# Re-ordering the steady-state schedule on all compute engines, with score and residual helpers split into smaller steps

A Trainium2 kernel in raw Bass, reviewed for correctness before it was run.

## The reference

~~~python
import numpy as np
import jax
import jax.numpy as jnp
def _softmax(x, axis=-1):
    return jax.nn.softmax(x, axis=axis)
def _gelu(x):
    return jax.nn.gelu(x, approximate=True)
def _silu(x):
    return jax.nn.silu(x)
def _sigmoid(x):
    return jax.nn.sigmoid(x)
def _layernorm(x, axis=-1, eps=1e-05):
    m = jnp.mean(x, axis=axis, keepdims=True)
    v = jnp.var(x, axis=axis, keepdims=True)
    return (x - m) / jnp.sqrt(v + eps)
def _scatter_add(tgt, idx, src, axis=0):
    return tgt.at[idx].add(src)
def _segment_sum(src, seg, n):
    return jax.ops.segment_sum(src, seg, n)
kernel_name = 'mk_xattn_ffn_d1_seqx_r4_dc8fda'
def setup_inputs(seed: int=0):
    np.random.seed(seed)
    _w = jnp.asarray
    def _rec_inputs():
        import jax
        import jax.numpy as jnp
        _rk = jax.random.key(seed)
        x = 7.22e-05 + 1 * jax.random.normal(jax.random.fold_in(_rk, 1), (16, 512, 256), jnp.float32)
        _lenS = 512 - jax.random.randint(jax.random.fold_in(_rk, 7), (16,), 0, max(1, 512 // 4) + 1, jnp.int32)
        _lenS2 = 64 - jax.random.randint(jax.random.fold_in(_rk, 8), (16,), 0, max(1, 64 // 4) + 1, jnp.int32)
        _ctx_1024P = jax.random.normal(jax.random.fold_in(_rk, 11), (16, 16, 256), jnp.float32)
        _ctx_1024c = jax.random.dirichlet(jax.random.fold_in(_rk, 511), 0.3 * jnp.ones((16,), jnp.float32), (16, 64))
        _ctx_1024t = jnp.einsum('bsk,bkd->bsd', _ctx_1024c, _ctx_1024P)
        _ctx_1024t = _ctx_1024t * jax.lax.rsqrt(jnp.mean(jnp.square(_ctx_1024t)) + 1e-12) * 0.953939
        ctx_1024 = 4.13588e-05 + 0.999923 * (_ctx_1024t + 0.3 * jax.random.normal(jax.random.fold_in(_rk, 611), (16, 64, 256), jnp.float32))
        _validS = jnp.arange(512)[None, :] < _lenS[:, None]
        _validS2 = jnp.arange(64)[None, :] < _lenS2[:, None]
        _causal = jnp.tril(jnp.ones((512, 512), dtype=bool))
        mask_SxS2_bk1 = jnp.broadcast_to(_validS2[0:1, :], (512, 64))
        return (x, ctx_1024, mask_SxS2_bk1)
    x, ctx_1024, mask_SxS2_bk1 = _rec_inputs()
    def _L0_xattn_setup():
        import jax, jax.numpy as jnp
        import numpy as np
        B, S, D, H = (4, 512, 256, 16)
        HD = D // H
        key = jax.random.key(seed)
        ks = jax.random.split(key, 16)
        inv = 1.0 / np.sqrt(D)
        inv_hd = 1.0 / np.sqrt(D)
        inp = {'query': jax.random.normal(ks[0], (B, S, D), jnp.float32), 'key': jax.random.normal(ks[1], (B, S, D), jnp.float32), 'value': jax.random.normal(ks[2], (B, S, D), jnp.float32), 'mask': jnp.triu(jnp.ones((S, S), jnp.bool_), k=1), 'Wq': jax.random.normal(ks[3], (D, D), jnp.float32) * inv, 'Wk': jax.random.normal(ks[4], (D, D), jnp.float32) * inv, 'Wv': jax.random.normal(ks[5], (D, D), jnp.float32) * inv, 'wq_h': jax.random.normal(ks[6], (D, HD), jnp.float32) * inv_hd, 'bq_h': jax.random.normal(ks[7], (HD,), jnp.float32) * inv_hd, 'wk_h': jax.random.normal(ks[8], (D, HD), jnp.float32) * inv_hd, 'bk_h': jax.random.normal(ks[9], (HD,), jnp.float32) * inv_hd, 'wv_h': jax.random.normal(ks[10], (D, HD), jnp.float32) * inv_hd, 'bv_h': jax.random.normal(ks[11], (HD,), jnp.float32) * inv_hd, 'Wo': jax.random.normal(ks[12], (D, D), jnp.float32) * inv}
        return inp
    _L0_xattn_all = _L0_xattn_setup()
    _L0_xattn_in = {k: v for k, v in _L0_xattn_all.items() if k in ('Wq', 'Wk', 'Wv', 'wq_h', 'bq_h', 'wk_h', 'bk_h', 'wv_h', 'bv_h', 'Wo')}
    del _L0_xattn_all
    def _L0_ffn_setup():
        import jax, jax.numpy as jnp
        import numpy as np
        def _binarize(w):
            alpha = jax.lax.stop_gradient(jnp.mean(jnp.abs(w), axis=1, keepdims=True))
            bw = alpha * jnp.sign(w)
            return w + jax.lax.stop_gradient(bw - w)
        key = jax.random.key(seed)
        k1, k2, k3, k4, k5 = jax.random.split(key, 5)
        D, H = (256, 1024)
        x = jax.random.normal(k1, (64, 196, D), dtype=jnp.float32)
        w1 = jax.random.normal(k2, (H, D), dtype=jnp.float32) * 0.02
        b1 = jax.random.normal(k3, (H,), dtype=jnp.float32) * 0.02
        w2 = jax.random.normal(k4, (D, H), dtype=jnp.float32) * 0.02
        b2 = jax.random.normal(k5, (D,), dtype=jnp.float32) * 0.02
        return {'x': x, 'w1': w1, 'b1': b1, 'w2': w2, 'b2': b2}
    _L0_ffn_all = _L0_ffn_setup()
    _L0_ffn_in = {k: v for k, v in _L0_ffn_all.items() if k in ('w1', 'b1', 'w2', 'b2')}
    del _L0_ffn_all
    return {'x': x, 'ctx_1024': ctx_1024, 'mask_SxS2_bk1': mask_SxS2_bk1, 'L0_xattn_Wq': _L0_xattn_in['Wq'], 'L0_xattn_Wk': _L0_xattn_in['Wk'], 'L0_xattn_Wv': _L0_xattn_in['Wv'], 'L0_xattn_wq_h': _L0_xattn_in['wq_h'], 'L0_xattn_bq_h': _L0_xattn_in['bq_h'], 'L0_xattn_wk_h': _L0_xattn_in['wk_h'], 'L0_xattn_bk_h': _L0_xattn_in['bk_h'], 'L0_xattn_wv_h': _L0_xattn_in['wv_h'], 'L0_xattn_bv_h': _L0_xattn_in['bv_h'], 'L0_xattn_Wo': _L0_xattn_in['Wo'], 'L0_ffn_w1': _L0_ffn_in['w1'], 'L0_ffn_b1': _L0_ffn_in['b1'], 'L0_ffn_w2': _L0_ffn_in['w2'], 'L0_ffn_b2': _L0_ffn_in['b2']}
def reference(x, ctx_1024, mask_SxS2_bk1, L0_xattn_Wq, L0_xattn_Wk, L0_xattn_Wv, L0_xattn_wq_h, L0_xattn_bq_h, L0_xattn_wk_h, L0_xattn_bk_h, L0_xattn_wv_h, L0_xattn_bv_h, L0_xattn_Wo, L0_ffn_w1, L0_ffn_b1, L0_ffn_w2, L0_ffn_b2):
    import jax
    import jax.numpy as jnp
    def _L0_xattn_ref(query, key, value, mask, Wq, Wk, Wv, wq_h, bq_h, wk_h, bk_h, wv_h, bv_h, Wo):
        import jax, jax.numpy as jnp
        import numpy as np
        B, S, D, H = (4, 512, 256, 16)
        HD = D // H
        q = jnp.einsum('bsd,de->bse', query, Wq)
        k = jnp.einsum('bsd,de->bse', key, Wk)
        v = jnp.einsum('bsd,de->bse', value, Wv)
        qh = jnp.einsum('bsd,dh->bsh', q, wq_h) + bq_h
        kh = jnp.einsum('bsd,dh->bsh', k, wk_h) + bk_h
        vh = jnp.einsum('bsd,dh->bsh', v, wv_h) + bv_h
        scores = jnp.einsum('bsh,bth->bst', qh, kh) / jnp.sqrt(jnp.float32(HD))
        scores = jnp.where(mask, jnp.float32(-1000000000.0), scores)
        attn = jax.nn.softmax(scores, axis=-1)
        out_h = jnp.einsum('bst,bth->bsh', attn, vh)
        out = jnp.tile(out_h, (1, 1, H))
        return jnp.einsum('bsd,de->bse', out, Wo)
    def _L0_ffn_ref(x, w1, b1, w2, b2):
        import jax, jax.numpy as jnp
        import numpy as np
        def _binarize(w):
            alpha = jax.lax.stop_gradient(jnp.mean(jnp.abs(w), axis=1, keepdims=True))
            bw = alpha * jnp.sign(w)
            return w + jax.lax.stop_gradient(bw - w)
        bw1 = _binarize(w1)
        h = jnp.einsum('bsd,hd->bsh', x, bw1) + b1
        h = jax.nn.gelu(h, approximate=False)
        bw2 = _binarize(w2)
        out = jnp.einsum('bsh,dh->bsd', h, bw2) + b2
        return out
    x = x + _L0_xattn_ref(_layernorm(x, axis=-1), ctx_1024, ctx_1024, mask_SxS2_bk1, L0_xattn_Wq, L0_xattn_Wk, L0_xattn_Wv, L0_xattn_wq_h, L0_xattn_bq_h, L0_xattn_wk_h, L0_xattn_bk_h, L0_xattn_wv_h, L0_xattn_bv_h, L0_xattn_Wo)
    x = x + _L0_ffn_ref(_layernorm(x, axis=-1), L0_ffn_w1, L0_ffn_b1, L0_ffn_w2, L0_ffn_b2)
    return x
_drawn_inputs = setup_inputs
def setup_inputs(seed=0):
    import zlib
    import numpy as np
    out = dict(_drawn_inputs(seed))
    spreads = {}
    factors = {'L0_xattn_bq_h': 3.185, 'L0_xattn_bk_h': 8.0, 'L0_ffn_b1': 8.0, 'L0_ffn_b2': 3.518}
    for name, (base, spread) in spreads.items():
        noise = np.random.default_rng([zlib.crc32(name.encode()), seed]).standard_normal(out[name].shape)
        drawn = base * np.exp(spread * noise) if base else spread * noise
        out[name] = jnp.asarray(drawn.astype(out[name].dtype))
    for name, factor in factors.items():
        out[name] = (out[name] * factor).astype(out[name].dtype)
    return out
~~~

## The kernel before

This version passed the check below.

Parts that the change does not touch are left out, as marked.

~~~python
from contextlib import ExitStack
import concourse.bass as bass
from concourse import mybir
ALU = mybir.AluOpType
ACT = mybir.ActivationFunctionType
AX = mybir.AxisListType
F32 = mybir.dt.float32
F16 = mybir.dt.float16
BF16 = mybir.dt.bfloat16
U32 = mybir.dt.uint32
U8 = mybir.dt.uint8
P = 128
EPS = 1e-5
MASKED = -1000000000.0
X_SCALE = 2048.0
H_TOP = 2.0 ** 14
E_SCALE = 2.0 ** 15
MV_TOP = 2.0 ** 10
LEAST_BOUND = 1e-20
def xattn_ffn_kernel(nc, x, ctx_in, mask, Wq, Wk, Wv, wq_h, bq_h, wk_h, bk_h, wv_h, bv_h, Wo,
                     w1, b1, w2, b2, out):
    B, S, D = x.shape
    SK = ctx_in.shape[1]
    HD = wq_h.shape[1]
    H = w1.shape[0]
    T = S // P
    KD = D // P
    C = H // P
    Q = C // 2
    KT = B * SK // P
    HALF = 512
    NH = B * SK // HALF
    PAIRS = B // 2
    SCORE_SCALE = float(HD) ** -0.5
    V_AT = 32
# ... lines 36 to 38 left out
    with ExitStack() as stack:
        def sb(name, shape, dt=F32):
            return stack.enter_context(nc.sbuf_tensor(name, shape, dt))
        def sem(name):
            return stack.enter_context(nc.semaphore(name))
# ... lines 44 to 105 left out
        magnitudes = sb("magnitudes", [P, C * D], BF16)
        x_in = [sb(f"x_in{n}", [P, T, D]) for n in range(2)]
        x_res = [ctx_sb[:, n * T:(n + 1) * T, :] for n in range(2)]
        st_raw = [[sb(f"st_raw{n}{m}", [P, T, 6]) for m in range(2)] for n in range(2)]
# ... lines 110 to 124 left out
        eT = sb("eT", [P, 2, T, P], F16)
        x1 = [sb(f"x1{n}", [P, T, D]) for n in range(2)]
        x1b = [sb(f"x1b{n}", [P, T, D]) for n in range(2)]
        x_hi = [sb(f"x_hi{n}", [P, KD, S], F16) for n in range(2)]
# ... lines 129 to 132 left out
        psY = [stack.enter_context(nc.psum_tensor(f"psY{n}", [P, 2, 512], F32)) for n in range(2)]
        psZ = [stack.enter_context(nc.psum_tensor(f"psZ{n}", [P, 512], F32)) for n in range(2)]
        psW = [stack.enter_context(nc.psum_tensor(f"psW{n}", [P, 512], F32)) for n in range(2)]
        Y = [psY[n // 2][:, n % 2, :] for n in range(4)]
        Z = [ps[:, :] for ps in psZ]
        W = [ps[:, :] for ps in psW]
# ... lines 139 to 179 left out
        c_copied = sem("c_copied")
        V_copied = sem("V_copied")
        magnitudes1 = sem("magnitudes1")
        magnitudes2 = sem("magnitudes2")
# ... lines 184 to 237 left out
        def wait(eng, s, v):
            if not isinstance(v, int) or v > 0:
                eng.wait_ge(s, v)
        def wait_apart(eng, s, v):
            if not isinstance(v, int) or v > 0:
                eng.wait_ge(s, v)
                eng.sem_inc(wait_carrier, 1)
        def has(i, par):
            return not isinstance(i, int) or 0 <= 2 * i + par < B
        def pipeline(eng, pair):
            pair(0)
# ... lines 249 to 257 left out
        def _(sp):
            def rows(w):
                return w.rearrange("(k p) n -> p k n", p=P)
            def load_x(i, par):
                wait(sp, normed[0], val(i, par - 2, 1, 1))
                sp.dma_start(x_in[par % 2][:, :, :], x_v[i * 2 + par, :, :, :]) \
                  .then_inc(x_loaded[par % 2], 16)
            def load_res(i, par):
# ... lines 266 to 292 left out
            def pair(i):
                for par in (2, 3):
                    if has(i, par):
                        load_res(i, par)
                for par in (4, 5):
                    if has(i, par):
                        load_x(i, par)
                if has(i, 0):
                    if has(i, -1):
                        store(i, -1)
                    store(i, 0)
# ... lines 304 to 313 left out
        def _(pool):
# ... lines 315 to 329 left out
            pool.wait_ge(gaps_zeroed, 3)
            def norm(i, par, n, src):
                wait_apart(pool, stats[n], val(i, par, 1, 1))
                nc.gpsimd.tensor_scalar(vare[n][:, :], st[n][par % 2][:, :, 1], 1.0, EPS, ALU.mult, ALU.add) \
# ... lines 334 to 360 left out
            def add_b2(i, par):
# ... lines 362 to 364 left out
                for j in range(T):
                    last = nc.gpsimd.tensor_tensor(x1b[n][:, j, :], x1[n][:, j, :], b2_bc[:, :],
                                                   ALU.add)
                last.then_inc(x1b_ready, 1)
            def add_residual(i, par, tiles=range(T), scaled=2):
                n = par % 2
                wait(pool, x1b_ready, val(i, par, 1, 1))
                wait_apart(pool, z_scaled, val(i, par, 2, scaled))
                for j in tiles:
                    last = nc.gpsimd.tensor_tensor(z_sb[n][:, j, :], z_sb[n][:, j, :],
                                                   x1b[n][:, j, :], ALU.add)
                last.then_inc(out_ready, 1)
            norm(0, 0, 0, x_in[0])
            norm(0, 1, 0, x_in[1])
            shift(0, 0)
            shift(0, 1)
            scale_sums(0, 0)
            scale_sums(0, 1)
            norm(0, 0, 1, x1[0])
            norm(0, 2, 0, x_in[0])
            norm(0, 3, 0, x_in[1])
            norm(0, 1, 1, x1[1])
            pool.wait_ge(loaded["b2"], 16)
            add_b2(0, 0)
            def pair(i):
                if has(i, 2):
                    shift(i, 2)
                if has(i, 0):
                    if has(i, -1):
                        add_residual(i, -1)
                    if has(i, 2):
                        shift(i, 3)
                    add_b2(i, 1)
                    if has(i, 2):
                        scale_sums(i, 2)
                        scale_sums(i, 3)
                    if has(i, 4):
                        norm(i, 4, 0, x_in[0])
                        norm(i, 5, 0, x_in[1])
                    if has(i, 2):
                        norm(i, 2, 1, x1[0])
                    add_residual(i, 0)
                    if has(i, 2):
                        norm(i, 3, 1, x1[1])
                        add_b2(i, 2)
                else:
                    add_residual(i, -1, tiles=range(2), scaled=1)
            pipeline(pool, pair)
        @block.scalar
        def _(act):
            act.dma_start(kh_sb[:, :, :], wk_h.rearrange("(k p) h -> p k h", p=P)).then_inc(loaded["kq_heads"], 16)
            act.dma_start(qh_sb[:, :, :], wq_h.rearrange("(k p) h -> p k h", p=P)).then_inc(loaded["kq_heads"], 16)
            act.dma_start(vh_sb[:, :, :], wv_h.rearrange("(k p) h -> p k h", p=P)).then_inc(loaded["v_head"], 16)
            for dst, src in ((bk_col[:, :], bk_h), (bv_col[V_AT:, :], bv_h), (bq_col[:, :], bq_h)):
                act.dma_start(dst, src.rearrange("(p a) -> p a", a=1)).then_inc(loaded["biases"], 16)
            def copy_xT(i, par, banks):
                m = par % 2
                wait(act, scored, val(i, par - 2, 1, 1))
                for n, k in enumerate(reversed(range(KD))):
                    wait(act, x_turned, val(i, par, KD, n + 1))
                    nc.scalar.activation(xT_hi[m][:, k, :], banks[k], ACT.Copy,
                                         scale=X_SCALE).then_inc(xT_hi_copied, 1)
            def copy_x1T(i, par):
                m = par % 2
                for n, k in enumerate(reversed(range(KD))):
                    wait(act, x1_turned, val(i, par, KD, n + 1))
                    nc.scalar.activation(x_hi[m][:, k, :], W[k], ACT.Copy,
                                         scale=X_SCALE).then_inc(hi_copied, 1)
            def exp(i, par):
                m = par % 2
                wait(act, e_summed, val(i, par - 2, 1, 1))
                wait(act, e_split, val(i, par - 2, 1, 1))
                wait(act, sc_shifted, val(i, par, 1, 1))
                nc.scalar.activation(e_sb[m][:, :, :], sc[m][:, :, :], ACT.Exp).then_inc(exped, 1)
            def round_e(i, par):
                m = par % 2
                wait(act, e_turned, val(i, par - 2, 1, 1))
                wait(act, exped, val(i, par, 1, 1))
                nc.scalar.activation(e_hl[m][:, :, 0, :], e_sb[m][:, :, :], ACT.Copy,
                                     scale=E_SCALE).then_inc(e_hi_done, 1)
            def copy_eT(i):
                wait(act, attended, val(i, -1, 2, 2))
                wait(act, e_turned, val(i, 1, 1, 1))
                nc.scalar.activation(eT[:, :, :, :].rearrange("p b j t -> p (b j t)"),
                                     psW[0][:, :].bitcast(F16), ACT.Copy).then_inc(eT_copied, 1)
            def gelu(i, par, c):
                wait(act, y_ready, val(i, par, C, c + 1))
                y = psY[c // 2 % 2][:, c % 2, :]
                nc.scalar.activation(y, y, ACT.Gelu, bias=b1_col[:, c:c + 1],
                                     scale=alpha1x[:, c:c + 1]).then_inc(gelu_done, 1)
            def round_h(i, par, q):
                wait(act, z_added, val(i, par - 1, Q, q + 1))
                wait(act, gelu_done, val(i, par, C, 2 * q + 2))
                nc.scalar.activation(h_hi[q][:, :, :], psY[q % 2][:, :, :], ACT.Copy,
                                     scale=h_scale[:, :]).then_inc(h_hi_done, 1)
            def hidden(i, par, q):
                gelu(i, par, 2 * q)
                gelu(i, par, 2 * q + 1)
                round_h(i, par, q)
            def copy_V(n):
                act.wait_ge(pe_V, n + 1)
# ... lines 466 to 525 left out
            copy_M(1)
            copy_c(1)
            copy_eT(0)
            signs_1()
            signs_2()
            row_sums_2()
            copy_x1T(0, 0)
            act.wait_ge(alpha1_ready, 1)
            act.wait_ge(b1_copied, 1)
            act.wait_ge(scales_ready, 1)
            def pair(i):
                first = isinstance(i, int) and i == 0
                second = isinstance(i, int) and i == 1
                if not has(i, 0):
                    return
                late = has(i, 2)
                hidden(i, 0, 0)
                if first:
                    copy_V(1)
                if late:
                    copy_xT(i, 2, W)
                if first:
                    copy_V(2)
                    copy_V(3)
                hidden(i, 0, 1)
                if late:
                    copy_xT(i, 3, W)
                hidden(i, 0, 2)
                copy_x1T(i, 1)
                if late:
                    exp(i, 2)
                    round_e(i, 2)
                    exp(i, 3)
                    round_e(i, 3)
                if first or second:
                    copy_V(4 + 2 * i)
                    copy_V(5 + 2 * i)
                hidden(i, 0, 3)
                if late:
                    copy_eT(i + 1)
                hidden(i, 1, 0)
                hidden(i, 1, 1)
                hidden(i, 1, 2)
                hidden(i, 1, 3)
                if late:
                    copy_x1T(i, 2)
            pipeline(act, pair)
        @block.vector
        def _(dve):
            def statistics(i, par, n, src):
                m = par % 2
                wait(dve, stats[n], val(i, par - 2, 1, 1))
                for j in range(T):
                    last = nc.vector.bn_stats(st_raw[n][m][:, j, :], src[:, j, :])
                last.then_inc(raw_stats[n], 1)
                wait(dve, normed[n], val(i, par - 2, 1, 1))
                wait_apart(dve, raw_stats[n], val(i, par, 1, 1))
                for j in range(T):
                    last = nc.vector.bn_aggr(st[n][m][:, j, :], st_raw[n][m][:, j, :])
                last.then_inc(stats[n], 1)
            def x_statistics(i, par):
                wait(dve, x_loaded[par % 2], dma_val(i, par))
                statistics(i, par, 0, x_in[par % 2])
            def split_xT(i, par, banks):
                m = par % 2
                for n, k in enumerate(reversed(range(KD))):
                    wait(dve, xT_hi_copied, val(i, par, KD, n + 1))
                    nc.vector.scalar_tensor_tensor(out=xT_lo[m][:, k, :], in0=banks[k], scalar=X_SCALE,
                                                   in1=xT_hi[m][:, k, :], op0=ALU.mult,
                                                   op1=ALU.subtract).then_inc(xT_copied, 1)
            def split_x1T(i, par):
                m = par % 2
                for n, k in enumerate(reversed(range(KD))):
                    wait(dve, hi_copied, val(i, par, KD, n + 1))
                    nc.vector.scalar_tensor_tensor(out=x_lo[m][:, k, :], in0=W[k], scalar=X_SCALE,
                                                   in1=x_hi[m][:, k, :], op0=ALU.mult,
                                                   op1=ALU.subtract).then_inc(lo_copied, 1)
            def scores(i, par, bank):
                m = par % 2
                wait(dve, scored, val(i, par, 1, 1))
                wait(dve, exped, val(i, par - 2, 1, 1))
                b0 = i * (2 * SK) + par * SK
                ps = bank.rearrange("p (j n t) -> p j n t", j=T, n=2)
                nc.vector.scalar_tensor_tensor(
                    out=sc[m][:, :, :], in0=ps[:, :, 0, :], scalar=score_unscale[:, :],
                    in1=c_sb[:, bass.ds(b0, SK)].unsqueeze(1).to_broadcast([P, T, SK]),
                    op0=ALU.mult, op1=ALU.add).then_inc(sc_steps, 1)
                wait(dve, sc_steps, val(i, par, 3, 1))
                nc.vector.scalar_tensor_tensor(
                    out=sc[m][:, :, :], in0=ps[:, :, 1, :], scalar=score_unscale[:, :],
                    in1=sc[m][:, :, :], op0=ALU.mult, op1=ALU.add).then_inc(sc_steps, 1)
                wait_apart(dve, sc_steps, val(i, par, 3, 2))
                nc.vector.copy_predicated(sc[m][:, :, :], mask_sb[:, :, :], masked_sb[:, :, :]) \
                    .then_inc(sc_steps, 1)
                wait(dve, sc_steps, val(i, par, 3, 3))
                nc.vector.tensor_reduce(nmax[m][:, :], sc[m][:, :, :], AX.X, ALU.max, negate=True) \
                    .then_inc(sc_maxed, 1)
            def split_e(i, par):
                m = par % 2
                wait(dve, e_hi_done, val(i, par, 1, 1))
                nc.vector.scalar_tensor_tensor(out=e_hl[m][:, :, 1, :], in0=e_sb[m][:, :, :],
                                               scalar=E_SCALE, in1=e_hl[m][:, :, 0, :],
                                               op0=ALU.mult, op1=ALU.subtract).then_inc(e_split, 1)
            def sum_e(i, par):
                m = par % 2
                wait(dve, exped, val(i, par, 1, 1))
                wait(dve, esum_used, val(i, par - 2, 1, 1))
                nc.vector.tensor_reduce(esum[m][:, :], e_sb[m][:, :, :], AX.X, ALU.add) \
                    .then_inc(e_summed, 1)
            def residual_and_statistics(i, par, banks):
                m = par % 2
                wait(dve, esum_used, val(i, par, 1, 1))
                nc.vector.reciprocal(einv[m][:, :], esum_scaled[m][:, :]).then_inc(einv_ready, 1)
                wait(dve, res_loaded[m], dma_val(i, par))
                wait(dve, x1b_ready, val(i, par - 2, 1, 1))
                wait(dve, einv_ready, val(i, par, 1, 1))
                for j in range(T):
                    if j % 2 == 0:
                        wait(dve, attended, val(i, par, 2, j // 2 + 1))
                    last = nc.vector.scalar_tensor_tensor(
                        out=x1[m][:, j, :], in0=banks[j // 2][:, (j % 2) * D:(j % 2 + 1) * D],
                        scalar=einv[m][:, j:j + 1], in1=x_res[m][:, j, :], op0=ALU.mult, op1=ALU.add)
                last.then_inc(x1_ready, 1)
                wait(dve, x1_ready, val(i, par, 1, 1))
                statistics(i, par, 1, x1[m])
            def lo(i, par, q):
                wait(dve, h_hi_done, val(i, par, Q, q + 1))
                nc.vector.scalar_tensor_tensor(out=h_lo[q][:, :, :], in0=psY[q % 2][:, :, :],
                                               scalar=h_scale[:, :], in1=h_hi[q][:, :, :],
                                               op0=ALU.mult, op1=ALU.subtract).then_inc(h_lo_done, 1)
            def scale_z(i, par):
                m = par % 2
                wait(dve, z_added, val(i, par, Q, Q))
                wait(dve, out_stored[m], dma_val(i, par - 2))
                for n in range(2):
                    nc.vector.tensor_tensor(
                        z_sb[m][:, 2 * n:2 * n + 2, :], Z[n].rearrange("p (j d) -> p j d", j=2),
                        alpha2_bc[:, :].unsqueeze(1).to_broadcast([P, 2, D]), ALU.mult) \
                        .then_inc(z_scaled, 1)
            def copy_V(n):
                dve.wait_ge(V_hi_copied, n + 1)
                nc.vector.scalar_tensor_tensor(
                    out=V_hl[:, 2 * n:2 * n + 2, 1, :],
                    in0=V_bank[n].rearrange("p (b d) -> p b d", b=2),
                    scalar=mv_scale[:, 1:2], in1=V_hl[:, 2 * n:2 * n + 2, 0, :],
                    op0=ALU.mult, op1=ALU.subtract).then_inc(V_copied, 1)
            def split_M(n):
                for k in range(KD):
                    m = n * KD + k
                    dve.wait_ge(M_hi_copied, m + 1)
                    part = M_hl[:, k, n * (B // 2):(n + 1) * (B // 2), :, :]
                    nc.vector.scalar_tensor_tensor(
                        out=part[:, :, 1, :], in0=M_bank[m].rearrange("p (b t) -> p b t", t=SK),
                        scalar=mv_scale[:, 0:1], in1=part[:, :, 0, :], op0=ALU.mult,
                        op1=ALU.subtract).then_inc(M_copied, 1)
            def bounds_of_hidden():
                dve.wait_ge(b1_copied, 1)
                nc.vector.scalar_tensor_tensor(out=b1_abs[:, :], in0=b1_col[:, :], scalar=-1.0,
                                               in1=b1_col[:, :], op0=ALU.mult, op1=ALU.max) \
                    .then_inc(scale_steps, 1)
                dve.wait_ge(magnitudes1, 1)
                nc.vector.tensor_scalar(alpha1x[:, :], abs1[:, :], 1.0 / (D * X_SCALE), None,
# ... lines 688 to 769 left out
            nc.vector.tensor_copy(wkvh[:, :, V_AT:], Y[1][:, 0:KD * HD]
                                  .rearrange("p (k h) -> p k h", k=KD)).then_inc(v_head_copied, 1)
            x_statistics(0, 0)
            dve.wait_ge(loaded["biases"], 48)
            dve.wait_ge(consts, 5)
            nc.vector.tensor_scalar(bq_rep[:, :], ones[0:HD, :], bq_col[:, :], None,
                                    ALU.mult).then_inc(bq_ready, 1)
            for rows, b in ((slice(0, HD), bk_col[:, :]), (slice(V_AT, V_AT + HD), bv_col[V_AT:, :])):
                nc.vector.scalar_tensor_tensor(out=bias_abs[rows, :], in0=b, scalar=-1.0, in1=b,
                                               op0=ALU.mult, op1=ALU.max).then_inc(bias_abs_ready, 1)
            largest_kv(0)
            copy_keys(0)
            largest_kv(1)
            copy_keys(1)
            dve.wait_ge(kv_maxed, NH)
            nc.vector.tensor_tensor(kv_max[:, NH:], kv_max[:, 0:1], kv_max[:, 1:2], ALU.max) \
                .then_inc(kv_maxed, 1)
            dve.wait_ge(kv_maxed, NH + 1)
            dve.wait_ge(bias_abs_ready, 2)
            for col, scale in ((0, SCORE_SCALE), (1, 1.0)):
                rows = slice(col * V_AT, col * V_AT + HD)
                nc.vector.tensor_scalar(mags[rows, col:col + 1], kv_max[rows, NH:], bias_abs[rows, :],
                                        scale, ALU.add, ALU.mult).then_inc(mags_ready, 1)
            dve.wait_ge(pe_wo_b1, 1)
            nc.vector.tensor_copy(wo_sum[V_AT:, :], Y[2][V_AT:V_AT + HD, 0:D]).then_inc(wo_copied, 1)
            nc.vector.tensor_copy(b1_col[:, :], Y[2][:, D:D + C]).then_inc(b1_copied, 1)
            dve.wait_ge(kq_heads_copied, 2)
            dve.wait_ge(wo_copied, 1)
            for col, src, at in ((2, wqhT[:, :], 0), (3, wo_sum[V_AT:, :], V_AT)):
                nc.vector.tensor_reduce(mags[at:at + HD, col:col + 1], src, AX.X, ALU.max,
                                        apply_absolute_value=True).then_inc(mags_ready, 1)
            dve.wait_ge(pe_mags, 1)
            nc.vector.tensor_reduce(mags_top[:, :], Z[1][0:4, 0:P], AX.X, ALU.max) \
                .then_inc(mags_top_ready, 1)
            dve.wait_ge(mags_top_ready, 1)
            nc.vector.tensor_scalar(mags_diag[:, :], ident[0:4, 0:4], mags_top[:, :], None,
                                    ALU.mult).then_inc(mags_diag_ready, 1)
            scales_of_M_and_V()
            split_xT(0, 0, W)
            split_M(0)
            x_statistics(0, 1)
            dve.wait_ge(c_copied, 1)
            dve.wait_ge(loaded["mask"], 16)
            scores(0, 0, W[0])
            split_xT(0, 1, Z)
            scores(0, 1, W[1])
            bounds_of_hidden()
            sum_e(0, 0)
            split_e(0, 0)
            sum_e(0, 1)
            split_e(0, 1)
            copy_V(0)
            largest_of_tops()
            residual_and_statistics(0, 0, W)
            hidden_scales()
            split_M(1)
            residual_and_statistics(0, 1, Z)
            x_statistics(0, 2)
            split_x1T(0, 0)
            x_statistics(0, 3)
            diagonals()
            scale_alpha2()
            def pair(i):
                first = isinstance(i, int) and i == 0
                second = isinstance(i, int) and i == 1
                prev = has(i, -1)
                late = has(i, 2)
                if prev:
                    lo(i, -1, 3)
                if not has(i, 0):
                    scale_z(i, -1)
                    dve.wait_ge(z_scaled, 2 * B)
                    dve.wait_ge(x1b_ready, B)
                    m = (B - 1) % 2
                    nc.vector.tensor_tensor(z_sb[m][:, 2:4, :], z_sb[m][:, 2:4, :], x1b[m][:, 2:4, :],
                                            ALU.add).then_inc(out_half_ready, 1)
                    return
                if first:
                    copy_V(1)
                if late:
                    split_xT(i, 2, W)
                if first:
                    copy_V(2)
                    copy_V(3)
                if prev:
                    scale_z(i, -1)
                lo(i, 0, 0)
                if late:
                    scores(i, 2, W[0])
                lo(i, 0, 1)
                if late:
                    split_xT(i, 3, W)
                    scores(i, 3, W[0])
                lo(i, 0, 2)
                split_x1T(i, 1)
                if first or second:
                    copy_V(4 + 2 * i)
                    copy_V(5 + 2 * i)
                if has(i, 4):
                    x_statistics(i, 4)
                if late:
                    split_e(i, 2)
                    split_e(i, 3)
                lo(i, 0, 3)
                if late:
                    sum_e(i, 2)
                    sum_e(i, 3)
                if has(i, 4):
                    x_statistics(i, 5)
                if late:
                    residual_and_statistics(i, 2, W)
                lo(i, 1, 0)
                scale_z(i, 0)
                lo(i, 1, 1)
                if late:
                    residual_and_statistics(i, 3, W)
                lo(i, 1, 2)
                if late:
                    split_x1T(i, 2)
            pipeline(dve, pair)
        @block.tensor
        def _(pe):
            def turn_square(n, w, name):
                pe.wait_ge(loaded[name], 16)
                for k in range(KD):
                    for m in range(KD):
                        last = nc.tensor.transpose(Y[n][:, k * D + m * P:k * D + (m + 1) * P],
                                                   w[:, m, k * P:(k + 1) * P], ident[:, :])
                last.then_inc(pe_wT, 1)
            def turn_context():
                pe.wait_ge(loaded["ctx"], 16)
                for k in range(KD):
                    for h in range(NH):
                        ps = (Z[0], Z[1], W[0], W[1])[k * NH + h]
                        for t in range(HALF // P):
                            last = nc.tensor.transpose(ps[:, t * P:(t + 1) * P],
                                                       ctx_sb[:, h * (HALF // P) + t, k * P:(k + 1) * P],
                                                       ident[:, :])
                        last.then_inc(pe_ctxT, 1)
            def key_and_query_heads():
                pe.wait_ge(loaded["kq_heads"], 32)
                pe.wait_ge(wT_copied, 1)
                for m in range(KD):
                    at = D + m * HD
                    for k in range(KD):
                        nc.tensor.matmul(Y[3][:, at:at + HD], wkT[:, k, m * P:(m + 1) * P],
                                         kh_sb[:, k, :], start=(k == 0), stop=(k == KD - 1))
                pe.wait_ge(wT_copied, 2)
                for k in range(KD):
                    last = nc.tensor.matmul(Y[3][0:HD, 0:D], qh_sb[:, k, :], wqT[:, k, :],
                                            start=(k == 0), stop=(k == KD - 1))
                last.then_inc(pe_kq_heads, 1)
            def value_head():
                pe.wait_ge(loaded["v_head"], 16)
                pe.wait_ge(wvT_copied, 1)
                for m in range(KD):
                    for k in range(KD):
# ... lines 927 to 982 left out
            def turn_w1():
                pe.wait_ge(loaded["w1"], 16)
                for n in range(4):
                    if n == 0:
                        pe.wait_ge(V_copied, 1)
                    elif n == 1:
                        pe.wait_ge(top_taken, 1)
# ... lines 990 to 1027 left out
            def turn_e(par):
# ... lines 1029 to 1034 left out
                last.then_inc(e_turned, 1)
            def attend(i, par, banks):
                for j in range(T):
                    for n in range(2):
                        last = nc.tensor.matmul(banks[j // 2][:, (j % 2) * D:(j % 2 + 1) * D],
                                                eT[:, par % 2, j, :], V_hl[:, i * 2 + par, n, :],
                                                start=(n == 0), stop=(n == 1))
                    if j % 2:
                        last.then_inc(attended, 1)
            def first_product(i, par, c):
                q = c // 2
                if c == 0:
# ... lines 1047 to 1055 left out
                last.then_inc(y_ready, 1)
            def second_product(i, par, q):
                if q == 0:
                    wait(pe, z_scaled, val(i, par - 1, 2, 2))
# ... lines 1060 to 1086 left out
            score_constants(0)
            pe.wait_ge(mags_all_copied, 1)
            pe.wait_ge(normed[0], 2)
            for k in reversed(range(KD)):
                turn(0, 1, k, Z[k])
            pe.wait_ge(M_copied, 2)
            score(0, 0, W[0])
            pe.wait_ge(c_copied, 1)
            values(0)
            score(0, 1, W[1])
            score_weights(1, 0)
            score_weights(1, 1)
            score_constants(1)
            pe.wait_ge(e_split, 1)
            turn_e(0)
            turn_top()
            pe.wait_ge(e_split, 2)
            turn_e(1)
            pe.wait_ge(eT_copied, 1)
            pe.wait_ge(V_copied, 1)
            attend(0, 0, W)
            attend(0, 1, Z)
            spread_top()
            turn_w1()
            turn_w2()
            pe.wait_ge(normed[1], 1)
            for k in reversed(range(KD)):
                turn(1, 0, k, W[k])
            for n in range(4):
                pe.wait_ge(sgn1T_ready, n + 1)
                pe.wait_ge(sgn2T_ready, n + 1)
            def pair(i):
                first = isinstance(i, int) and i == 0
                second = isinstance(i, int) and i == 1
                prev = has(i, -1)
                late = has(i, 2)
                if prev:
                    second_product(i, -1, 2)
                if not has(i, 0):
                    second_product(i, -1, 3)
                    return
                first_product(i, 0, 0)
                first_product(i, 0, 1)
                if first:
                    pe.wait_ge(x1_ready, 2)
                    values(1)
                    sum_alpha2()
                if late:
                    wait(pe, lo_copied, val(i, 0, KD, KD))
                    wait(pe, normed[0], val(i, 2, 1, 1))
                    for k in reversed(range(KD)):
                        turn(0, 2, k, W[k])
                if prev:
                    second_product(i, -1, 3)
                if first:
                    pe.wait_ge(alpha2_ready, 1)
                    values(2)
                    pe.wait_ge(V_copied, 2)
                    values(3)
                first_product(i, 0, 2)
                if late:
                    score(i, 2, W[0])
                first_product(i, 0, 3)
                if late:
                    wait(pe, normed[0], val(i, 3, 1, 1))
                    turn(0, 3, 1, W[1])
                    wait(pe, sc_steps, val(i, 2, 3, 2))
                    turn(0, 3, 0, W[0])
                if first:
                    pe.wait_ge(V_copied, 4)
                second_product(i, 0, 0)
                first_product(i, 0, 4)
                if late:
                    score(i, 3, W[0])
                first_product(i, 0, 5)
                wait(pe, normed[1], val(i, 1, 1, 1))
                if late:
                    turn(1, 1, 1, W[1])
                    wait(pe, sc_steps, val(i, 3, 3, 2))
                    turn(1, 1, 0, W[0])
                else:
                    wait(pe, lo_copied, val(i, 0, KD, KD))
                    turn(1, 1, 1, W[1])
                    turn(1, 1, 0, W[0])
                second_product(i, 0, 1)
                if first or second:
                    wait(pe, lo_copied, val(i, 1, KD, KD))
                    values(4 + 2 * i)
                    values(5 + 2 * i)
                first_product(i, 0, 6)
                first_product(i, 0, 7)
                second_product(i, 0, 2)
                first_product(i, 1, 0)
                first_product(i, 1, 1)
                if late:
                    if first or second:
                        pe.wait_ge(V_copied, 6 + 2 * i)
                    wait(pe, lo_copied, val(i, 1, KD, KD))
                    wait(pe, e_split, val(i, 3, 1, 1))
                    turn_e(2)
                    turn_e(3)
                    wait(pe, eT_copied, i + 2)
                    attend(i, 2, W)
                second_product(i, 0, 3)
                first_product(i, 1, 2)
                first_product(i, 1, 3)
                second_product(i, 1, 0)
                if late:
                    wait(pe, x1_ready, val(i, 2, 1, 1))
                    attend(i, 3, W)
                first_product(i, 1, 4)
                first_product(i, 1, 5)
                second_product(i, 1, 1)
                first_product(i, 1, 6)
                first_product(i, 1, 7)
                if late:
                    wait(pe, x1_ready, val(i, 3, 1, 1))
                    wait(pe, normed[1], val(i, 2, 1, 1))
                    for k in reversed(range(KD)):
                        turn(1, 2, k, W[k])
            pipeline(pe, pair)
_INS = ['x', 'ctx_1024', 'mask_SxS2_bk1', 'L0_xattn_Wq', 'L0_xattn_Wk', 'L0_xattn_Wv', 'L0_xattn_wq_h',
        'L0_xattn_bq_h', 'L0_xattn_wk_h', 'L0_xattn_bk_h', 'L0_xattn_wv_h', 'L0_xattn_bv_h',
        'L0_xattn_Wo', 'L0_ffn_w1', 'L0_ffn_b1', 'L0_ffn_w2', 'L0_ffn_b2']
def kernel(**inputs):
    import numpy as _np
    import concourse.bacc as _bacc
    from concourse import mybir as _mybir
    from concourse.bass_utils import run_bass_kernel_spmd as _run
    nc = _bacc.Bacc("TRN2", target_bir_lowering=False, num_devices=1)
    arrays, args = {}, []
    for name in _INS:
        a = _np.ascontiguousarray(inputs[name])
        arrays[f"in_{name}"] = a
        args.append(nc.dram_tensor(f"in_{name}", a.shape, _mybir.dt.from_np(a.dtype), kind="ExternalInput").ap())
    out = nc.dram_tensor("out_x", arrays["in_x"].shape, _mybir.dt.float32, kind="ExternalOutput").ap()
    xattn_ffn_kernel(nc, *args, out)
    r = _run(nc, [arrays], core_ids=[0])
    return r.results[0]["out_x"]
~~~

## The change

The change fills idle time in the two-image software pipeline without altering any arithmetic. The tensor engine's second products run one step further behind the first products, so that matmuls for later hidden chunks are issued before the engine needs `h_lo`. On the vector engine, `scores` and `residual_and_statistics` are split so that the parts other engines wait for run earlier and masking or statistics run later. The scalar and Pool queues are re-ordered to match: `copy_eT` moves ahead of the last `round_h`, `copy_x1T` ahead of the last `hidden`, and the second input normalisation goes to the end of the Pool pair.

~~~diff
--- before.py
+++ after.py
@@ -399,14 +399,16 @@
                         scale_sums(i, 2)
                         scale_sums(i, 3)
                     if has(i, 4):
                         norm(i, 4, 0, x_in[0])
-                        norm(i, 5, 0, x_in[1])
                     if has(i, 2):
                         norm(i, 2, 1, x1[0])
                     add_residual(i, 0)
                     if has(i, 2):
                         norm(i, 3, 1, x1[1])
+                    if has(i, 4):
+                        norm(i, 5, 0, x_in[1])
+                    if has(i, 2):
                         add_b2(i, 2)
                 else:
                     add_residual(i, -1, tiles=range(2), scaled=1)
             pipeline(pool, pair)
@@ -559,17 +561,19 @@
                     round_e(i, 3)
                 if first or second:
                     copy_V(4 + 2 * i)
                     copy_V(5 + 2 * i)
-                hidden(i, 0, 3)
+                gelu(i, 0, 6)
+                gelu(i, 0, 7)
                 if late:
                     copy_eT(i + 1)
+                round_h(i, 0, 3)
                 hidden(i, 1, 0)
                 hidden(i, 1, 1)
                 hidden(i, 1, 2)
+                if late:
+                    copy_x1T(i, 2)
                 hidden(i, 1, 3)
-                if late:
-                    copy_x1T(i, 2)
             pipeline(act, pair)
         @block.vector
         def _(dve):
             def statistics(i, par, n, src):
@@ -613,8 +617,10 @@
                 wait(dve, sc_steps, val(i, par, 3, 1))
                 nc.vector.scalar_tensor_tensor(
                     out=sc[m][:, :, :], in0=ps[:, :, 1, :], scalar=score_unscale[:, :],
                     in1=sc[m][:, :, :], op0=ALU.mult, op1=ALU.add).then_inc(sc_steps, 1)
+            def mask_and_max(i, par):
+                m = par % 2
                 wait_apart(dve, sc_steps, val(i, par, 3, 2))
                 nc.vector.copy_predicated(sc[m][:, :, :], mask_sb[:, :, :], masked_sb[:, :, :]) \
                     .then_inc(sc_steps, 1)
                 wait(dve, sc_steps, val(i, par, 3, 3))
@@ -631,9 +637,9 @@
                 wait(dve, exped, val(i, par, 1, 1))
                 wait(dve, esum_used, val(i, par - 2, 1, 1))
                 nc.vector.tensor_reduce(esum[m][:, :], e_sb[m][:, :, :], AX.X, ALU.add) \
                     .then_inc(e_summed, 1)
-            def residual_and_statistics(i, par, banks):
+            def residual(i, par, banks):
                 m = par % 2
                 wait(dve, esum_used, val(i, par, 1, 1))
                 nc.vector.reciprocal(einv[m][:, :], esum_scaled[m][:, :]).then_inc(einv_ready, 1)
                 wait(dve, res_loaded[m], dma_val(i, par))
@@ -645,10 +651,11 @@
                     last = nc.vector.scalar_tensor_tensor(
                         out=x1[m][:, j, :], in0=banks[j // 2][:, (j % 2) * D:(j % 2 + 1) * D],
                         scalar=einv[m][:, j:j + 1], in1=x_res[m][:, j, :], op0=ALU.mult, op1=ALU.add)
                 last.then_inc(x1_ready, 1)
+            def x1_statistics(i, par):
                 wait(dve, x1_ready, val(i, par, 1, 1))
-                statistics(i, par, 1, x1[m])
+                statistics(i, par, 1, x1[par % 2])
             def lo(i, par, q):
                 wait(dve, h_hi_done, val(i, par, Q, q + 1))
                 nc.vector.scalar_tensor_tensor(out=h_lo[q][:, :, :], in0=psY[q % 2][:, :, :],
                                                scalar=h_scale[:, :], in1=h_hi[q][:, :, :],
@@ -810,21 +817,25 @@
             x_statistics(0, 1)
             dve.wait_ge(c_copied, 1)
             dve.wait_ge(loaded["mask"], 16)
             scores(0, 0, W[0])
+            mask_and_max(0, 0)
             split_xT(0, 1, Z)
             scores(0, 1, W[1])
+            mask_and_max(0, 1)
             bounds_of_hidden()
             sum_e(0, 0)
             split_e(0, 0)
             sum_e(0, 1)
             split_e(0, 1)
             copy_V(0)
             largest_of_tops()
-            residual_and_statistics(0, 0, W)
+            residual(0, 0, W)
+            x1_statistics(0, 0)
             hidden_scales()
             split_M(1)
-            residual_and_statistics(0, 1, Z)
+            residual(0, 1, Z)
+            x1_statistics(0, 1)
             x_statistics(0, 2)
             split_x1T(0, 0)
             x_statistics(0, 3)
             diagonals()
@@ -850,43 +861,49 @@
                     split_xT(i, 2, W)
                 if first:
                     copy_V(2)
                     copy_V(3)
+                if late:
+                    scores(i, 2, W[0])
+                lo(i, 0, 0)
+                if late:
+                    mask_and_max(i, 2)
+                    split_xT(i, 3, W)
+                lo(i, 0, 1)
                 if prev:
                     scale_z(i, -1)
-                lo(i, 0, 0)
-                if late:
-                    scores(i, 2, W[0])
-                lo(i, 0, 1)
-                if late:
-                    split_xT(i, 3, W)
+                if late:
                     scores(i, 3, W[0])
+                    mask_and_max(i, 3)
                 lo(i, 0, 2)
                 split_x1T(i, 1)
                 if first or second:
                     copy_V(4 + 2 * i)
                     copy_V(5 + 2 * i)
+                if late:
+                    split_e(i, 2)
+                    split_e(i, 3)
                 if has(i, 4):
                     x_statistics(i, 4)
-                if late:
-                    split_e(i, 2)
-                    split_e(i, 3)
                 lo(i, 0, 3)
                 if late:
                     sum_e(i, 2)
                     sum_e(i, 3)
+                    residual(i, 2, W)
+                lo(i, 1, 0)
+                if late:
+                    x1_statistics(i, 2)
+                lo(i, 1, 1)
+                if late:
+                    residual(i, 3, W)
+                scale_z(i, 0)
+                if late:
+                    x1_statistics(i, 3)
+                lo(i, 1, 2)
+                if late:
+                    split_x1T(i, 2)
                 if has(i, 4):
                     x_statistics(i, 5)
-                if late:
-                    residual_and_statistics(i, 2, W)
-                lo(i, 1, 0)
-                scale_z(i, 0)
-                lo(i, 1, 1)
-                if late:
-                    residual_and_statistics(i, 3, W)
-                lo(i, 1, 2)
-                if late:
-                    split_x1T(i, 2)
             pipeline(dve, pair)
         @block.tensor
         def _(pe):
             def turn_square(n, w, name):
@@ -1120,10 +1137,11 @@
                 second = isinstance(i, int) and i == 1
                 prev = has(i, -1)
                 late = has(i, 2)
                 if prev:
+                    second_product(i, -1, 1)
+                if not has(i, 0):
                     second_product(i, -1, 2)
-                if not has(i, 0):
                     second_product(i, -1, 3)
                     return
                 first_product(i, 0, 0)
                 first_product(i, 0, 1)
@@ -1136,9 +1154,9 @@
                     wait(pe, normed[0], val(i, 2, 1, 1))
                     for k in reversed(range(KD)):
                         turn(0, 2, k, W[k])
                 if prev:
-                    second_product(i, -1, 3)
+                    second_product(i, -1, 2)
                 if first:
                     pe.wait_ge(alpha2_ready, 1)
                     values(2)
                     pe.wait_ge(V_copied, 2)
@@ -1151,11 +1169,10 @@
                     wait(pe, normed[0], val(i, 3, 1, 1))
                     turn(0, 3, 1, W[1])
                     wait(pe, sc_steps, val(i, 2, 3, 2))
                     turn(0, 3, 0, W[0])
-                if first:
-                    pe.wait_ge(V_copied, 4)
-                second_product(i, 0, 0)
+                if prev:
+                    second_product(i, -1, 3)
                 first_product(i, 0, 4)
                 if late:
                     score(i, 3, W[0])
                 first_product(i, 0, 5)
@@ -1167,44 +1184,47 @@
                 else:
                     wait(pe, lo_copied, val(i, 0, KD, KD))
                     turn(1, 1, 1, W[1])
                     turn(1, 1, 0, W[0])
-                second_product(i, 0, 1)
+                if first:
+                    pe.wait_ge(V_copied, 4)
+                second_product(i, 0, 0)
                 if first or second:
                     wait(pe, lo_copied, val(i, 1, KD, KD))
                     values(4 + 2 * i)
                     values(5 + 2 * i)
                 first_product(i, 0, 6)
                 first_product(i, 0, 7)
-                second_product(i, 0, 2)
+                second_product(i, 0, 1)
                 first_product(i, 1, 0)
-                first_product(i, 1, 1)
                 if late:
                     if first or second:
                         pe.wait_ge(V_copied, 6 + 2 * i)
                     wait(pe, lo_copied, val(i, 1, KD, KD))
                     wait(pe, e_split, val(i, 3, 1, 1))
                     turn_e(2)
                     turn_e(3)
+                first_product(i, 1, 1)
+                second_product(i, 0, 2)
+                if late:
                     wait(pe, eT_copied, i + 2)
                     attend(i, 2, W)
-                second_product(i, 0, 3)
                 first_product(i, 1, 2)
                 first_product(i, 1, 3)
-                second_product(i, 1, 0)
+                second_product(i, 0, 3)
+                first_product(i, 1, 4)
                 if late:
                     wait(pe, x1_ready, val(i, 2, 1, 1))
                     attend(i, 3, W)
-                first_product(i, 1, 4)
                 first_product(i, 1, 5)
-                second_product(i, 1, 1)
-                first_product(i, 1, 6)
-                first_product(i, 1, 7)
+                second_product(i, 1, 0)
                 if late:
                     wait(pe, x1_ready, val(i, 3, 1, 1))
                     wait(pe, normed[1], val(i, 2, 1, 1))
                     for k in reversed(range(KD)):
                         turn(1, 2, k, W[k])
+                first_product(i, 1, 6)
+                first_product(i, 1, 7)
             pipeline(pe, pair)
 _INS = ['x', 'ctx_1024', 'mask_SxS2_bk1', 'L0_xattn_Wq', 'L0_xattn_Wk', 'L0_xattn_Wv', 'L0_xattn_wq_h',
         'L0_xattn_bq_h', 'L0_xattn_wk_h', 'L0_xattn_bk_h', 'L0_xattn_wv_h', 'L0_xattn_bv_h',
         'L0_xattn_Wo', 'L0_ffn_w1', 'L0_ffn_b1', 'L0_ffn_w2', 'L0_ffn_b2']
~~~

## The check

The check is the build for the chip, then a run in the instruction-level simulator with its race detector on. The run must end, and the outputs must be finite and agree with the reference within bounds. The ways it can end:

A. it passes
B. a data race: two accesses to the same memory (SBUF, PSUM or DRAM) that nothing orders, a PSUM bank conflict among them
C. a semaphore race: a wait that different increments can meet, or an increment or clear that is not ordered with a wait and can change what the wait sees
D. deadlock or hang: instructions wait on each other for ever, whether the build finds the cycle, the simulator stops, or the run times out
E. NaN or inf turns up in an output or on the way
F. wrong values: finite, but they differ from the reference by more than the check allows
G. a read of memory that was never written or still holds another tile's data, or an access out of bounds
H. the build refuses the kernel: no space, an operand or instruction that the hardware rules do not allow, or a check of the builder such as low-precision accumulation
I. the chip stops the program with an error

## The review, before the run

Every operation and operand is unchanged; only queue order moves. The risks are a cycle between engines, or a guard that used to be implied by the old order. Names below are relative to pair `i`; SP is `second_product`, FP is `first_product`.

**Second products and `h_hi`/`h_lo`.** SP order is now (-1,1), (-1,2), (-1,3), (0,0), (0,1), (0,2), (0,3), (1,0), with (1,1) opening the next pair. `z_added` still rises in image and q order. `round_h` waits `z_added, val(i, par - 1, Q, q + 1)`. For image 0 this needs (-1,0) from the previous pair, then (-1,1), (-1,2) and (-1,3). Each is issued before the PE work that depends on that `round_h`. `lo` inherits the guard through `h_hi_done`.

**Z banks.** SP(0,0) needs `scale_z(-1)`, which needs SP(-1,3), now before FP(0,4). SP(1,0) needs `scale_z(0)`. That follows `residual(3)`, which needs `attend(3)`, and the attend is issued before FP(1,5) and SP(1,0). No cycle. In pair 0 the `V_copied, 4` wait moved together with SP(0,0).

**W banks.**
- `turn(0,2)` follows `lo_copied` of image 0.
- `score(2)` needs `split_xT(2)`, which still precedes `scores(2)`.
- `turn(0,3,0,W[0])` waits for two `sc_steps`. These are the two PSUM reads left in `scores`; `mask_and_max` touches only SBUF.
- `turn(1,1)` waits for the same count for image 3.
- `values(4+2i)` and `turn_e` follow `lo_copied` of image 1, and `turn_e` also follows `V_copied, 6 + 2 * i`.
- `attend(2)` follows `eT_copied`, and `attend(3)` follows `x1_ready` of image 2.
- `turn(1,2)` follows `x1_ready` of image 3.

**ACT moves.** `copy_eT` needs `turn_e(3)`, which needs `split_e(3)`. On DVE that precedes `lo(0,3)`, so it does not depend on the delayed `round_h(0,3)`. Of the `lo` steps, FP(1,0) needs only `lo(0,2)`. `copy_x1T(2)` precedes `hidden(1,3)`, and PE turns x1 before FP(1,6). It overwrites `x_hi[0]`, last read by FP(0,7), and `gelu(0,7)` has already waited for that `y_ready`.

**DVE split.** `sc_steps` remains 1, 2, 3 per image, because `mask_and_max(2)` precedes `scores(3)`. Every preamble call received its second half. `x1_statistics` keeps its `x1_ready` wait.

**Pool.** `normed[0]` and `normed[1]` each still rise in image order. `norm(5,0)` needs `x_statistics(5)`, which ends the DVE pair. Its consumer is `turn(0,3)` of the next pair, which waits for the count. `norm(3,1)` still precedes `add_b2` of that image. `add_residual(0)` still precedes `add_b2(2)`, which overwrites `x1b`.

**Ends.** In pair 7 `late` is false: `lo(1,0)`, `lo(1,1)`, `scale_z(0)`, `lo(1,2)` agree with PE's SP(0,3), FP(1,4), FP(1,5), SP(1,0). Pair 8 issues SP(-1,1..3) and DVE runs `lo(-1,3)` first, so all four products of image 15 run. In pair 0 `prev` is false and the negative products are skipped.

**Least trusted place.** FP overwrites `psY[q % 2]` and needs the `lo` from two chunks earlier. In the old order, SP of that chunk always came first on PE and waited for it. Now FP(0,4) precedes SP(0,0), and FP(0,0) precedes SP(-1,2). FP therefore needs its own `h_lo_done` wait, and those lines are not shown. `first_product` computes `q = c // 2` before its waits, and the author repeats waits such as `lo_copied` even where they are redundant, so the wait is very likely there. If it is missing, the result is a PSUM race.

Hidden step semaphores inside `norm` could also depend on the order between n=0 and n=1. The visible ones are all indexed by `[n]`.

Numerics, shapes and storage are unchanged.

Chances: A 84%, B 7%, C 1%, D 5%, E 0.5%, F 1%, G 0.5%, H 0.5%, I 0.5%.

Forecast: A

## The result

The version passed the check. It also gave the right result on a Trainium2 chip.

## An earlier try

An earlier version of this change deadlocked:

~~~text
DeadlockException: Deadlock detected!
simulate(): machine quiescent with 46 timeline(s) still parked — deadlock:
  core 0 I-1704: parked on SemWait { wait: SyncWait { sync_type: semaphore, id: 200, ant_name: Some("hi_copied"), wait_mode: sem_ge_imm, wait_value: Some(5), wait_reg: None }, receive_overhead_ns: 7 }
  core 0 I-1706: parked on DeviceAcquire { device: Engine { engine: DVE, component: WAIT_STAGE }, role: OTHER, parts: DeviceParts { mask: 65535, mode: 0 } }
  core 0 I-1708: parked on DeviceAcquire { device: Engine { engine: DVE, component: WAIT_STAGE }, role: OTHER, parts: DeviceParts { mask: 65535, mode: 0 } }
  core 0 I-2752: parked on DeviceAcquire { device: Engine { engine: PE, component: WAIT_STAGE }, role: OTHER, parts: DeviceParts { mask: 65535, mode: 0 } }
  core 0 I-2752: parked on SemWait { wait: SyncWait { sync_type: semaphore, id: 181, ant_name: Some("normed1"), wait_mode: sem_ge_imm, wait_value: Some(3), wait_reg: None }, receive_overhead_ns: 29 }
  core 0 I-2753: parked on DeviceAcquire { device: Engine { engine: PE, component: WAIT_STAGE }, role: OTHER, parts: DeviceParts { mask: 65535, mode: 0 } }
[cut]
~~~

From that version to this one:

~~~diff
--- before.py
+++ after.py
@@ -394,24 +394,26 @@
                         add_residual(i, -1)
                     if has(i, 2):
                         shift(i, 3)
                     add_b2(i, 1)
                     if has(i, 2):
                         scale_sums(i, 2)
                         scale_sums(i, 3)
                     if has(i, 4):
                         norm(i, 4, 0, x_in[0])
-                        norm(i, 5, 0, x_in[1])
                     if has(i, 2):
                         norm(i, 2, 1, x1[0])
                     add_residual(i, 0)
                     if has(i, 2):
                         norm(i, 3, 1, x1[1])
+                    if has(i, 4):
+                        norm(i, 5, 0, x_in[1])
+                    if has(i, 2):
                         add_b2(i, 2)
                 else:
                     add_residual(i, -1, tiles=range(2), scaled=1)
             pipeline(pool, pair)
         @block.scalar
         def _(act):
             act.dma_start(kh_sb[:, :, :], wk_h.rearrange("(k p) h -> p k h", p=P)).then_inc(loaded["kq_heads"], 16)
             act.dma_start(qh_sb[:, :, :], wq_h.rearrange("(k p) h -> p k h", p=P)).then_inc(loaded["kq_heads"], 16)
             act.dma_start(vh_sb[:, :, :], wv_h.rearrange("(k p) h -> p k h", p=P)).then_inc(loaded["v_head"], 16)
~~~

## Which parts matter

Each of these was run through the same check:

- the change without its part at lines 403 to 566 (from `norm(i, 5, 0, x_in[1])`) of the kernel before: deadlocked ("DeadlockException: Deadlock detected! / simulate(): machine quiescent with 46 timeline(s) still parked — deadlock: /   core 0 I-1704: parked on SemWait { wait: SyncWait { sync_type: semaphore, id: 200, ant_name: Some("hi_copied"), wait_mode: sem_ge_imm, wait_value: Some(5), wait_reg: None }, receive_overhead_ns: 7 }")
- the change without its part at lines 1124 to 1171 (from `second_product(i, -1, 2)`) of the kernel before: failed with a data race ("PsumBankConflict: PSUM bank conflict (core 0): DVE READ(psZ0) and the earlier PE WRITE(psZ0) both use PSUM bank 4, partitions 0-31, and nothing orders them: the earlier instruction is PE instruction #2277 and engine DVE is only synchronized with PE instructions through #2265. Two engines may not access one 2048-byte PSUM bank within the same 32-partition quadrant at the same time, reads included and whether or not their bytes overlap (here partitions 0-127 on PE and 0-127 on DVE): the bank is one single-ported RAM per partition and the hardware does not ")

## Why

The change keeps every operand and moves only queue positions, so each moved wait must still find its producer ahead of anything that depends on that wait.

**Pool order, decided by runs.** DVE now ends the pair with `split_x1T(i, 2)` and then `x_statistics(i, 5)`. The earlier try kept `norm(i, 5, 0, x_in[1])` on Pool ahead of `norm(i, 2, 1, x1[0])`, and it deadlocked in pair 0:

- DVE waits at `split_x1T(0, 2)` for `hi_copied` 5, the first copy of image 2. `x_statistics(0, 5)` is behind it.
- ACT's `copy_x1T(0, 2)` needs the turn on PE.
- PE waits at that turn for `normed1` 3, which comes from Pool's `norm(0, 2, 1, x1[0])`.
- That norm is behind `norm(0, 5, 0, x_in[1])`, whose `wait_apart(pool, stats[n], val(i, par, 1, 1))` needs `x_statistics(0, 5)`.

The DVE and PE waits are in the tool text; the places of ACT and Pool are read from the code. The final version puts `norm(i, 5, 0, x_in[1])` after both x1 norms, with only `add_b2(i, 2)` behind it in the pair. That Pool move is the only difference from the earlier try. The run without lines 403 to 566 deadlocked with the same first message; it also dropped the `copy_eT`/`round_h` move, whose own need was not run.

**Second-product order.** `scale_z` waits `z_added, val(i, par, Q, Q)`, with Q = 4. `z_added` is a count and does not name a product. The run without lines 1124 to 1171 kept the later edits, so it issued `second_product(i, 0, 1)` twice and (1,1) never. If each product raises `z_added` once (the line is left out), image 0's count is complete after (0,2), with (0,3) still to come.

In pairs with `late`, `residual(i, 3, W)` waits for `attended`, and `attend(i, 3, W)` follows (0,3) on PE, so the read stays ordered. In pair 7 `late` is false, and `lo(i, 1, 1)` ties DVE to PE no further than `first_product(i, 1, 3)`, directly before (0,3). This fits the printed conflict on `psZ0`, though the message names no trip. The run shows that the edits must go together, and does not test the lag itself. In the final order all four products of each image run once, in q order.

**`copy_eT` ahead of `round_h(i, 0, 3)`.** PE issues `turn_e(3)` after `first_product(i, 1, 0)` and before anything that needs `h_lo[3]` of image 0. Had it stood after `second_product(i, 0, 3)`, that product would need `lo(0,3)`, which needs `round_h(0,3)`, which waits behind `copy_eT` for the turn: a cycle (not run).

**`scores` split.** `mask_and_max(i, 2)` precedes `scores(i, 3, W[0])` on DVE. In pair 0 image 2 takes `sc_steps` 7, 8 and 9. With the two swapped, the first step of `scores(3)` would take the count to 9, and its next wait is for 10, while the steps that raise the count further, `mask_and_max(i, 2)` among them, would stand behind it on DVE: a hang (not run). PE may overwrite W[0] after step 2 because `mask_and_max` touches no PSUM.

**Z reuse.** `scale_z(i, 0)` follows `residual(i, 3, W)`. `attend(i, 3, W)` precedes `second_product(i, 1, 0)` on PE, so the `z_scaled` wait there can be met.

**Not settled.** `first_product(i, 0, 4)` now precedes `second_product(i, 0, 0)`, so that product's wait no longer protects `psY[0]` until `lo(i, 0, 0)` has read it. The race detector found nothing, so some order exists, but the lines that would hold it are left out.

## On a chip

The kernel gave the right result on a Trainium2 chip, so what stays open is timing that neither run met. The Trainium skill's PSUM page says the hardware does not arbitrate a bank collision and that colliding reads mostly get wrong data, so there the kernel depends on its semaphores. The clean race-detector run supports that ordering; one good chip run by itself would not.

## The review in hindsight

The forecast was right. Tracing the waits engine by engine decided it, in particular the order of `attend`, `scale_z` and second products, and the last pair, where `late` is false. The doubt about `first_product` and `psY` was fair: the pass shows that some order exists, and the lines are left out.

There is one real gap. The Pool paragraph says "`norm(5,0)` needs `x_statistics(5)`, which ends the DVE pair" and then looks only at its consumer in the next pair. It does not ask what stands behind `norm(5,0)` on Pool, nor what stands before `x_statistics(i, 5)` on DVE. The earlier try failed exactly there: with `norm(i, 2, 1, x1[0])` behind `norm(5,0)`, `split_x1T(i, 2)` could never be met. Two printed lines close the point: `norm(i, 2, 1, x1[0])` now comes before `norm(i, 5, 0, x_in[1])` on Pool, and `split_x1T(i, 2)` precedes `x_statistics(i, 5)` on DVE. The review does not say that the Pool move is what keeps the kernel from hanging.

## What to carry to other kernels

When work moves later in one engine's queue, find every engine that waits for it and list what stands behind that wait; anything there that the moved work, or a step now ahead of it in its own queue, needs directly or through other engines closes a cycle. Here, moving a statistics step on DVE forced a matching move on Pool, and without it the kernel deadlocked. When steps behind a counting semaphore are re-ordered, check that each step is issued exactly once. The partial re-order here issued one product twice and dropped another, and ended in a PSUM bank conflict.
